# A change to a kernel

A Trainium2 kernel in raw Bass. Each change is traced through the code before it is run; then its result is given, and at the end why.

## The inputs

From the reference program:

~~~python
kernel_name = 'mk_seq_postln_d2_jaxref_r4_e9c903'
~~~

The reference program's inputs, by name, type and shape:

~~~text
L0_attn_x: float32 [8, 512, 256]
L0_attn_Wqkv: float32 [256, 768]
L0_attn_Wproj: float32 [256, 256]
L0_attn_bproj: float32 [256]
L0_attn_alpha: float32 [16]
L0_attn_beta: float32 [16]
L0_attn_gamma: float32 [16]
L0_attn_A: float32 [4, 32, 32]
L0_attn_Wphi1: float32 [4, 32, 16]
L0_attn_bphi1: float32 [4, 16]
L0_attn_Wphi2: float32 [4, 16, 4]
L0_attn_bphi2: float32 [4, 4]
L0_attn_Wpsi1: float32 [4, 32, 32]
L0_attn_bpsi1: float32 [4, 32]
L0_attn_ln_g: float32 [4, 32]
L0_attn_ln_b: float32 [4, 32]
L0_attn_Wpsi2: float32 [4, 32, 4]
L0_attn_bpsi2: float32 [4, 4]
L0_attn_mixing: float32 [4]
L0_attn_temp_scale: float32 []
L0_ffn_slot_query: float32 [1, 16, 256]
L0_ffn_d_Wq: float32 [256, 256]
L0_ffn_d_Wk: float32 [256, 256]
L0_ffn_d_Wv: float32 [256, 256]
L0_ffn_d_Wo: float32 [256, 256]
L0_ffn_d_bq: float32 [256]
L0_ffn_d_bk: float32 [256]
L0_ffn_d_bv: float32 [256]
L0_ffn_d_bo: float32 [256]
L0_ffn_c_Wq: float32 [256, 256]
L0_ffn_c_Wk: float32 [256, 256]
L0_ffn_c_Wv: float32 [256, 256]
L0_ffn_c_Wo: float32 [256, 256]
L0_ffn_c_bq: float32 [256]
L0_ffn_c_bk: float32 [256]
L0_ffn_c_bv: float32 [256]
L0_ffn_c_bo: float32 [256]
L0_ffn_e_ln_g: float32 [16, 256]
L0_ffn_e_ln_b: float32 [16, 256]
L0_ffn_e_W1: float32 [16, 256, 1024]
L0_ffn_e_b1: float32 [16, 1024]
L0_ffn_e_Wg: float32 [16, 256, 1024]
L0_ffn_e_bg: float32 [16, 1024]
L0_ffn_e_W2: float32 [16, 1024, 256]
L0_ffn_e_b2: float32 [16, 256]
L1_attn_Wq: float32 [256, 256]
L1_attn_Wk: float32 [256, 256]
L1_attn_Wv: float32 [256, 256]
L1_attn_Wo: float32 [256, 256]
L1_attn_gn_weight: float32 [256]
L1_attn_gn_bias: float32 [256]
L1_ffn_wqkv: float32 [2, 256, 1536]
L1_ffn_q_scale: float32 [2, 64]
L1_ffn_k_scale: float32 [2, 64]
L1_ffn_wo: float32 [2, 512, 256]
L1_ffn_ln_g: float32 [2, 256]
L1_ffn_ln_b: float32 [2, 256]
L1_ffn_w1: float32 [2, 256, 1364]
L1_ffn_b1: float32 [2, 1364]
L1_ffn_w2: float32 [2, 682, 256]
L1_ffn_b2: float32 [2, 256]
~~~

## The kernel

This version passes the check below. Parts that the changes do not touch are left out, as marked.

~~~python
import concourse.bass as bass
from concourse import mybir
from contextlib import ExitStack
F32 = mybir.dt.float32
BF16 = mybir.dt.bfloat16
ACT = mybir.ActivationFunctionType
ALU = mybir.AluOpType
AX = mybir.AxisListType
P = 128
SEQS, TOKENS, CH = 8, 512, 256
TILES = TOKENS // P
CHUNKS = CH // P
EPS = 1e-5
def split(ap, *sizes):
    names = "abcd"[:len(sizes)]
    return ap.rearrange(f"p ({' '.join(names)}) -> p {' '.join(names)}", **dict(zip(names, sizes)))
def spread(ap, shape):
    while len(ap.shape) < len(shape):
        ap = ap.unsqueeze(len(ap.shape))
    return ap.to_broadcast(list(shape))
# ... lines 21 to 25 left out
    def wait_ge(self, sem, value):
        if isinstance(sem, str):
            value += self.continues.get(sem, ("", 0))[1] if value else 0
            sem = self.s[sem]
        if value > self.seen.get(id(sem), 0):
            self.seen[id(sem)] = value
            self.e.wait_ge(sem, value)
class Chain:
    def __init__(self, sem):
        self.sem, self.n = sem, 0
    def up(self):
        self.n += 1
        return self.sem
class Ring:
    def __init__(self, banks, uses, counts):
        self.banks, self.place, self.uses, self.counts = banks, {u: n for n, u in enumerate(uses)}, uses, counts
    def bank(self, use):
        return self.banks[self.place[use] % len(self.banks)]
    def emptied(self, use):
        n = self.place[use] - len(self.banks)
        if n < 0:
            return None
        kind, unit, index = self.uses[n]
        name, per, first, step = self.counts[kind]
        return name, unit * per + index // step + first
class Columns:
    def __init__(self, arena, at, end):
        self.arena, self.at, self.end = arena, at, end
    def take(self, n):
        at = self.at
# ... lines 56 to 58 left out
UNITS, UNIT, HALF, HD1, H1 = 32, 4, 8, 16, 16
# ... lines 60 to 62 left out
def tasks1():
    at = {(u, t): [] for u in range(-LAG, UNITS) for t in range(TILES)}
    at[-1, 2].append(("gate", 0, 1))
    for k in range(2, 9):
        at[k // 2 - 1, 1 + 2 * (k % 2)].append(("gate", 0, k))
    for b in range(SEQS):
        at[b, 3].append(("bias", b, 0))
    for k in range(SEQS):
        if k + 1 < SEQS:
            for h in (0, 1):
                for side in (0, 1):
                    at[4 * k + 2 * h, side].append(("qk", 2 * k + 2 + h, side))
            if k:
                for t, step in enumerate(((4 * k + 1, 0), (4 * k + 1, 2), (4 * k + 1, 3), (4 * k + 3, 1))):
                    at[step].append(("v", k + 1, t))
        if k:
            b = k - 1
            at[4 * k, 0].append(("gather", b, 0))
            at[4 * k + 1, 1].append(("inverse", b, 0))
            at[4 * k + 2, 0].append(("scale", b, 0))
            at[4 * k + 2, 1].append(("scale", b, 1))
            for t, step in enumerate(((4 * k + 2, 3), (4 * k + 3, 0), (4 * k + 3, 2), (4 * k + 3, 3))):
                at[step].append(("proj", b, t))
            at[4 * k + 3, 3].append(("norm", b, 0))
            if k + 1 < SEQS:
# ... lines 88 to 107 stand in the diff
        self.whole = [r.take(2 * TOKENS) for _ in range(2)]
        self.parts = [split(r.take(3 * TOKENS // 2).bitcast(BF16), 3, TOKENS) for _ in range(2)]
        self.rows16 = [r.take(TOKENS // 2).bitcast(BF16) for _ in range(2)]
        values = [r.take(TILES * RUN)]
        self.ex = [split(r.take(UNIT * TOKENS), UNIT, TOKENS) for _ in range(3)]
        values.append(r.take(TILES * RUN))
        self.values = [split(v, TILES, RUN) for v in values]
# ... lines 115 to 123 left out
        self.factor = split(r.take(32), 4, SEQS)
        self.sums = [r.take(4 * TOKENS) for _ in range(2)]
        self.norm1 = [r.take(64) for _ in range(2)]
        here = r.at
        self.few, self.dens = r.take(64), r.take(4 * TOKENS)
        r.at = here
        g = r.take(16 + 9 * P)
        self.wqk = split(r.take(1024), CHUNKS, H1, 2 * HD1)
# ... lines 132 to 136 left out
        once = self.sums[1]
# ... lines 138 to 141 left out
        self.dens_dram = nc.dram_tensor("dens", (SEQS, 2, UNIT, 4 * TOKENS), F32).ap()
        self.at1 = tasks1()
        uses = []
        for u in range(-LAG, UNITS):
            for t in range(TILES):
                if shift_at(u, t):
                    uses.append(("shift", u + 1, 0))
                uses += [x for x in self.at1[u, t] if x[0] in MISC]
# ... lines 150 to 156 stand in the diff
            for t in range(TILES):
                yield u, t
    def bank1(self, use):
        return self.psum[:, (self.misc_early if use in self.misc_early.place else self.misc).bank(use)]
    def exp_bank1(self, k):
        late = (UNITS - LAG) * TILES * UNIT
        return 3 + k % 2 if k < late else (3, 4, 0, 1, 2)[(k - late) % 5]
    def tensor1(self, e, w):
# ... lines 165 to 167 left out
        before = None
        for u, t in self.steps1():
            for j in range(UNIT):
                n = u + LAG
                if n < UNITS:
# ... lines 173 to 175 left out
                    if k >= 3:
                        w.wait_ge("a_m", k - 2)
                    e.matmul(self.psum[:, k % 3], stack[0:STACK, 0, j, t * P:(t + 1) * P], stack[0:STACK, 1, j, :],
                             start=True, stop=True).then_inc(s["a_max"], 1)
                if u >= 0:
# ... lines 181 to 186 left out
                    elif late >= 2:
                        w.wait_ge("a_m", 4 * TILES * UNITS)
# ... lines 189 to 195 left out
            if shift_at(u, t):
                self.tensor1_task(e, w, "shift", u + 1, 0)
# ... lines 198 to 200 left out
        for kind, unit, index in TAIL:
# ... lines 202 to 205 left out
    def tensor1_values(self, e, w, u, t):
        s, b, g, k = self.s, u // 4, u % 4, u * TILES + t
        ex, v, bank = self.ex[k % 3], self.values[b % 2], self.psum[:, 5]
# ... lines 209 to 212 left out
        elif t == 0:
            w.wait_ge("a_out", u)
# ... lines 215 to 218 left out
    def tensor1_task(self, e, w, kind, unit, index):
# ... lines 220 to 222 left out
        if kind not in MISC:
            return
        use = (kind, unit, index)
        bank = self.bank1(use)
        if use in self.misc_early.place:
# ... lines 228 to 232 left out
        elif emptied and emptied[0] == "slot":
# ... lines 234 to 236 left out
        if kind == "qk":
# ... lines 238 to 249 left out
        elif kind == "shift":
# ... lines 251 to 255 left out
        elif kind == "proj":
            sums = self.sums[unit % 2]
            w.wait_ge("a_scale", 2 * unit + 2)
            w.wait_ge("l_wproj", 16)
            for g in range(2):
                at = 2 * g * TOKENS + index * P
                i = e.matmul(bank[:, 0:CH], sums[:, at:at + P], self.w1proj[:, g], start=g == 0, stop=g == 1)
            i.then_inc(s["a_proj"], 1)
        elif kind == "turn0" or kind == "turn1":
            c = 1 if kind == "turn1" else 0
            w.wait_ge("a_norm", unit + 1)
# ... lines 267 to 272 stand in the diff
            flat = lambda ap: ap.rearrange("p h s -> p (h s)")
            w.wait_ge("l_slot", 32)
            if index:
                w.wait_ge("s_blk", 1)
            for c in range(CHUNKS):
                for f in range(CHUNKS):
                    if index == 0:
                        i = e.matmul(bank[:, c * 16:c * 16 + 16], self.slot_w[0][:, f, c * P:(c + 1) * P], split(self.S("slotT"), CHUNKS, 16)[:, f], start=f == 0, stop=f == 1)
# ... lines 281 to 286 left out
        s, bank = self.s, self.psum[:, 5]
# ... lines 288 to 294 left out
    def tensor1_gate(self, e, w, k, bank):
        s, S = self.s, self.S
        ax, hid, phi, psi, dev, sq, rs, pg, psi2 = self.g_area
        qk = ax
        w.wait_ge("a_gated", GATE_IN[k])
        w.wait_ge("l_small", 16)
        if k == 1:
            i = e.matmul(bank[:, 0:P], S("a_phi1")[0:32], qk[0:32], start=True, stop=True)
        elif k == 2:
            i = e.matmul(bank[0:16, 0:P], S("a_phi2"), hid, start=True, stop=True)
        elif k == 3:
            i = e.matmul(bank[:, 0:P], S("a_A")[0:32], qk[0:32], start=True, stop=True)
# ... lines 307 to 314 left out
        elif k == 8:
            terms, place = split(psi2, 4, 4, SEQS), split(S("spread16"), 4, P)
            for j in range(4):
                i = e.matmul(split(bank[:, 0:32], 4, SEQS), place[0:16, j], terms[0:16, :, j, :], start=j == 0, stop=j == 3)
        i.then_inc(s["a_gate"], 1)
    def scalar1(self, e, w):
# ... lines 321 to 323 left out
        for u, t in self.steps1():
# ... lines 325 to 332 left out
            if shift_at(u, t):
# ... lines 334 to 337 left out
                e.activation(self.rows16[n % 2][0:ROWS * UNIT], self.bank1(("shift", n, 0))[0:ROWS * UNIT], ACT.Copy).then_inc(s["a_rows"], 1)
            for task in self.at1[u, t]:
                self.scalar1_task(e, w, *task)
        for kind, unit, index in TAIL:
# ... lines 342 to 345 left out
    def scalar1_task(self, e, w, kind, unit, index):
        s, S, bank = self.s, self.S, self.bank1((kind, unit, index)) if kind in MISC else None
        if kind == "qk":
# ... lines 349 to 352 left out
            elif n >= 2:
                w.wait_ge("a_cutv", n - 1)
            whole = self.whole[n % 2][:, 0:TOKENS]
            if index == 0:
                w.wait_ge("a_setup", 1)
                e.activation(whole, bank, ACT.Copy, scale=self.alpha[:, unit % 2:unit % 2 + 1]).then_inc(s["a_whole"], 1)
            else:
                e.activation(whole, bank, ACT.Copy).then_inc(s["a_whole"], 1)
        elif kind == "v":
# ... lines 362 to 365 left out
            e.activation(split(self.values[unit % 2][:, index, 16:RUN], H1, 32)[:, :, 0:HD1], split(bank[:, 0:CH], H1, HD1), ACT.Copy).then_inc(s["a_vr"], 1)
        elif kind == "turn1":
            w.wait_ge("a_put1", unit + 1)
            e.activation(self.xT[:, unit, 1, 1:], bank, ACT.Copy).then_inc(s["a_xTa"], 1)
        elif kind == "slot" and index == 1:
            w.wait_ge("s_mm", 2)
            e.activation(self.meet.rearrange("p a b -> p (a b)"), bank, ACT.Copy).then_inc(s["s_met"], 1)
        elif kind == "mean":
            w.wait_ge("x%d" % unit, 16)
            for c in range(CHUNKS):
                n = 2 * unit + c
                spare = self.ex[n // 4][:, n % 4] if n < 12 else split(self.sums[0], 4, TOKENS)[:, n % 4]
                i = e.activation(spare, self.xT[:, unit, c, 1:], ACT.Copy, scale=1.0 / TOKENS, accum_out=self.g_mean[:, c, unit:unit + 1])
# ... lines 379 to 383 left out
        elif kind == "gate":
# ... lines 385 to 394 left out
    def vector1(self, e, w):
        s, S = self.s, self.S
        own = self.own1 = Chain(s["a_dve"])
        w.wait_ge("l_keep", 16)
        e.tensor_scalar(self.alpha, S("a_alpha"), HD1 ** -0.5 / 0.72, None, ALU.mult).then_inc(s["a_setup"], 1)
        e.tensor_copy(self.ident16, self.ident).then_inc(own.up(), 1)
        first = EARLY1.index(("qk", 1, 0))
        for task in EARLY1[:first]:
            self.vector1_task(e, w, *task)
        self.vector1_setup(e, w)
        for task in EARLY1[first:]:
            self.vector1_task(e, w, *task)
        before = None
        for u, t in self.steps1():
            n = u + LAG
            for j in range(UNIT):
                if j == 2 and before is not None and before[1] == TILES - 1:
                    self.vector1_aside(e, w, before[0])
                if n < UNITS:
                    k = (n * TILES + t) * UNIT + j
                    w.wait_ge("a_max", k + 1)
                    e.tensor_reduce(split(self.maxima[n % 2][:, 0:16], TILES, UNIT)[:, t, j:j + 1], self.psum[:, k % 3], AX.X, ALU.max, negate=True).then_inc(s["a_m"], 1)
# ... lines 417 to 422 left out
        for kind, unit, index in TAIL:
# ... lines 424 to 428 left out
        s, S, own = self.s, self.S, self.own1
# ... lines 430 to 444 left out
    def vector1_aside(self, e, w, u):
# ... lines 446 to 449 left out
        e.tensor_copy(self.sums[b % 2][:, g * TOKENS:(g + 1) * TOKENS], self.psum[:, 5]).then_inc(s["a_out"], 1)
    def vector1_shift(self, e, w, n):
        s, own, g = self.s, self.own1, n % 4
        mx, rest = (split(self.maxima[n % 2][:, at:at + 16], TILES, UNIT) for at in (0, 16))
        out = self.shift16[g]
        w.wait_ge("a_m", 16 * (n + 1))
# ... lines 456 to 464 left out
    def vector1_task(self, e, w, kind, unit, index):
        s, own, bank = self.s, self.own1, self.bank1((kind, unit, index)) if kind in MISC else None
        if kind == "qk" and unit < 2:
            self.cut1(e, w, own, s["a_cutv"], unit, index)
        elif kind == "inverse":
            w.wait_ge("a_den_l", 16 * (unit + 1))
            e.reciprocal(self.few, self.few).then_inc(s["a_inv"], 1)
        elif kind == "scale":
            sums = self.sums[unit % 2]
            w.wait_ge("a_inv_l", 64 * (unit + 1))
            w.wait_ge("a_gated", 15)
            cols = [slice(g * TOKENS, (g + 1) * TOKENS) for g in (2 * index, 2 * index + 1)]
            for g in range(2):
                e.scalar_tensor_tensor(sums[:, cols[g]], sums[:, cols[g]], self.factor[:, 2 * index + g, unit:unit + 1], self.dens[:, cols[g]],
# ... lines 479 to 484 stand in the diff
            w.wait_ge("a_bias", unit + 1)
            e.tensor_tensor(x, x, bank[:, 0:CH], ALU.add).then_inc(s["a_x"], 1)
        elif kind == "norm":
            self.stats_of(e, w, "a_x", [4 * unit + t + 1 for t in range(TILES)], self.norm1[unit % 2], self.x_nat[:, unit], s["a_stat"])
        elif kind == "apply":
            w.wait_ge("a_rstd", unit + 1)
            self.normalise(e, self.norm1[unit % 2], self.x_nat[:, unit], s["a_norm"])
        elif kind == "turn0":
            w.wait_ge("a_put0", unit + 1)
            e.tensor_copy(self.xT[:, unit, 0, 1:], bank).then_inc(s["a_xTd"], 1)
        elif kind == "gate":
            self.vector1_gate(e, w, index, bank)
        elif kind == "slot" and index == 0:
# ... lines 498 to 502 left out
            for f in range(CHUNKS):
                i = e.tensor_tensor(self.q_blk[:, f], repeated(self.q_T[:, f], 16), spread(head_of[:, f], [P, 16, 16]), ALU.mult)
            i.then_inc(s["s_blk"], 1)
        elif kind == "slot" and index == 2:
# ... lines 507 to 521 left out
    def vector1_gate(self, e, w, k, bank):
        s, S, own, gated = self.s, self.S, self.own1, self.s["a_gated"]
# ... lines 524 to 537 left out
        elif k == 6:
            e.tensor_scalar(rs, bank[:, 0:P], 1.0 / 32, EPS, ALU.mult, ALU.add).then_inc(gated, 1)
            w.wait_ge(gated, 10)
            e.reciprocal(rs, sq).then_inc(own.up(), 1)
# ... lines 542 to 551 left out
        elif k == 8:
            e.scalar_tensor_tensor(self.factor, split(bank[:, 0:32], 4, SEQS), 1.0, spread(S("a_gamma"), [P, 4, SEQS]), ALU.add, ALU.mult).then_inc(gated, 1)
    def gpsimd1(self, e, w):
        s = self.s
        own = self.ownp1 = Chain(s["a_pool"])
# ... lines 557 to 561 left out
        w.wait_ge("a_cutv", 4)
# ... lines 563 to 575 left out
        for task in TAIL:
            self.gpsimd1_task(e, w, *task)
    def gpsimd1_task(self, e, w, kind, unit, index):
        s, own = self.s, self.ownp1
        if kind == "qk" and unit >= 2:
# ... lines 581 to 585 left out
        elif kind == "gather":
            w.wait_ge("a_out", 4 * unit + 4)
            w.wait_ge("a_gated", 15)
            if unit:
                w.wait_ge("a_inv_s", 16 * unit)
                w.wait_ge("a_scale", 2 * unit)
            for g in range(2):
                rows = split(self.sums[unit % 2][0 if g else HD1:P:32], 2, 2, TOKENS)[:, :, g]
                e.dma_start(split(self.dens_dram[unit, 0], 2, 2, TOKENS)[:, :, g], rows).then_inc(s["a_den_s"], 16)
            w.wait_ge("a_den_s", 32 * (unit + 1))
            e.dma_start(self.few, self.dens_dram[unit, 0].rearrange("j t -> (j t)").rearrange("(p n) -> p n", p=P)).then_inc(s["a_den_l"], 16)
        elif kind == "inverse":
            w.wait_ge("a_inv", unit + 1)
            e.dma_start(self.dens_dram[unit, 1].rearrange("j t -> (j t)").rearrange("(p n) -> p n", p=P), self.few).then_inc(s["a_inv_s"], 16)
            w.wait_ge("a_inv_s", 16 * (unit + 1))
            for j in range(4):
                e.dma_start(self.dens[32 * j:32 * j + 32], self.dens_dram[unit, 1, j:j + 1].to_broadcast([32, 4 * TOKENS])).then_inc(s["a_inv_l"], 16)
        elif kind == "norm":
            w.wait_ge("a_stat", unit + 1)
            self.rsqrt(e, w, self.norm1[unit % 2], s["a_rstd"])
    def sync1(self, e, w):
        s, n_before = self.s, 0
        self.load1(e, "x", 1, 2, 3, 4, 5, 6, 7)
        self.sync1_task(e, w, "qk", 0, 0)
        self.sync1_task(e, w, "qk", 0, 1)
        e.dma_start(self.wqk, split(self.dram["a_wqk"], CHUNKS, H1, 2 * HD1)).then_inc(s["l_wqk"], 16)
        self.fetch1(e, w, 0)
        self.fetch1(e, w, 1)
        self.sync1_task(e, w, "qk", 1, 0)
        self.sync1_task(e, w, "qk", 1, 1)
# ... lines 616 to 618 left out
        for u, t in self.steps1():
# ... lines 620 to 633 left out
            if t == 2 and u == 0:
                for k, name in enumerate(("d_Wq", "d_WkT")):
# ... lines 636 to 656 left out
    def sync1_task(self, e, w, kind, unit, index):
        s = self.s
        if kind != "qk":
            return
        n = 2 * unit + index
        if n < 4:
            w.wait_ge("a_cutv", n + 1)
# ... lines 664 to 666 left out
        to = self.stacks_dram[unit, index].rearrange("(n d) (h t) -> n (d h) t", d=HD1, h=HALF)
        if index == 0:
            runs = ((0, part[:, 0:3]), (3, part[:, 0:2]), (5, part[:, 0:1]))
        else:
            runs = ((0, repeated(part[:, 0], 3)), (3, repeated(part[:, 1], 2)), (5, part[:, 2:3]))
        for at, src in runs:
            e.dma_start(to[at:at + src.shape[1]].rearrange("n q t -> q n t"), src).then_inc(s["a_st%d" % index], 16)
H2, SLOTS2, EXPERTS, HIDDEN = 16, 16, 16, 1024
# ... lines 675 to 683 stand in the diff
            "h_mm", "h_v", "h_p", "h_hT", "h_zero", "q_mm", "q_x", "x_up", "x_act", "x_turn", "x_hidT", "x_down", "x_back", "x_mul", "x_out",
            "k_mm", "k_kv", "c_kb", "c_vb", "c_vo", "c_cp", "c_sc", "c_sub", "c_exp", "c_rden", "c_mul", "c_turn", "c_aT", "c_av", "c_x"]
    SEMS += ["l_e%d" % n for n in range(RING2)]
    CONTINUES = {"c_stat": ("a_stat", 8), "c_rstd": ("a_rstd", 8), "c_norm": ("a_rows", 32), "c_put0": ("a_put0", 8), "c_put1": ("a_put1", 8),
                 "c_xT0": ("a_whole", 32), "c_xT1": ("a_xTa", 8)}
    def layout2(self):
        r = Columns(self.arena, self.R, self.R + 11296)
# ... lines 691 to 696 left out
        self.wv_d = self.arena[:, wide:wide + 512 + HD1]
# ... lines 698 to 719 left out
        self.wo_d.append(split(self.arena[:, r.end:r.end + 512], 2, CH))
# ... lines 721 to 727 left out
    def tensor2_slot(self, e, w, n):
        s, ps, a, b, c = self.s, self.psum, n, n - 1, n - 2
        if n == 0:
            w.wait_ge("a_m", 512)
# ... lines 732 to 734 left out
        for t in range(2):
            if a < SEQS:
                w.wait_ge("a_xTa", a + 1)
                w.wait_ge("a_xTd", a + 1)
# ... lines 739 to 743 left out
            if 0 <= b < SEQS:
# ... lines 745 to 749 left out
                for k in range(TILES):
                    i = e.transpose(ps[:, 2 + t, k * P:(k + 1) * P], split(self.work2[b % 2][:, 0:1024], 2, TOKENS)[:, t, k * P:(k + 1) * P], self.ident)
                i.then_inc(s["s_turn"], 1)
        if c >= 0:
            w.wait_ge("s_aT", 2 * c + 2)
            w.wait_ge("a_out", 32)
# ... lines 756 to 762 left out
    def tensor2_queries(self, e, w, units):
        for unit in units:
            b, f = QUERIES[unit]
# ... lines 766 to 770 left out
    def tensor2(self, e, w):
# ... lines 772 to 775 left out
        w.wait_ge("a_out", 32)
# ... lines 777 to 789 left out
        for c in range(CHUNKS):
            i = e.transpose(ps[:, 2, c * P:(c + 1) * P], self.h2[:, c * P:(c + 1) * P], self.ident)
        i.then_inc(s["h_mm"], 1)
        w.wait_ge("h_v", 2)
        for c in range(CHUNKS):
            i = e.transpose(ps[:, 5, c * P:(c + 1) * P], self.o2[:, c * P:(c + 1) * P], self.ident)
# ... lines 796 to 801 left out
        for q in range(4):
# ... lines 803 to 819 left out
            for n in range(2):
                if q:
                    w.wait_ge("x_hidT", 2 * (q - 1) + n + 1)
                for f in range(4):
                    i = e.transpose(ps[:, 4 + n, f * P:(f + 1) * P], self.u2[:, (4 * n + f) * P:(4 * n + f + 1) * P], self.ident)
# ... lines 825 to 838 left out
            for c in range(CHUNKS):
                i = e.transpose(ps[:, 6, 256 + c * P:256 + (c + 1) * P], self.tmp2[:, c * P:(c + 1) * P], self.ident)
            i.then_inc(s["x_down"], 1)
        w.wait_ge("x_out", 5)
        for n, name in enumerate(("c_Wk", "c_Wv")):
# ... lines 844 to 848 left out
        for n in range(SEQS + 4):
            a, c, d = n, n - 2, n - 4
            if 0 <= c < SEQS:
                w.wait_ge("c_mul", c + 1)
                for pair in range(2):
                    bank = self.bank2(w, "pT%d" % pair, c)
                    for t in (2 * pair, 2 * pair + 1):
                        for f in range(CHUNKS):
                            at = (2 * (t % 2) + f) * P
                            i = e.transpose(bank[:, at:at + P], self.s2[c % 3][:, (2 * t + f) * P:(2 * t + f + 1) * P], self.ident)
# ... lines 859 to 884 left out
            if 0 <= d < SEQS:
                w.wait_ge("c_norm", d + 1)
                for k in range(CHUNKS):
                    bank = self.bank2(w, "turn%d" % k, d)
                    for t in range(TILES):
                        i = e.transpose(bank[:, t * P:(t + 1) * P], self.x_nat[:, d, t, k * P:(k + 1) * P], self.ident)
                    i.then_inc(s["c_put%d" % k], 1)
# ... lines 892 to 899 stand in the diff
        if place >= 2:
            kind, unit = uses[place - 2]
            w.wait_ge(*{"vo": ("c_cp", unit + 1), "pT0": ("c_aT", 2 * unit + 1), "pT1": ("c_aT", 2 * unit + 2), "turn0": ("c_xT0", unit + 1), "turn1": ("c_xT1", unit + 1)}[kind])
        return self.psum[:, 4 + place % 2]
    @property
    def uses2(self):
        uses = []
        for n in range(SEQS + 4):
            uses += [("pT0", n - 2), ("pT1", n - 2)] * (0 <= n - 2 < SEQS) + [("vo", n)] * (n < SEQS) + [("turn0", n - 4), ("turn1", n - 4)] * (0 <= n - 4)
# ... lines 909 to 922 left out
    def scalar2_queries(self, e, w, units):
        for unit in units:
            b, f = QUERIES[unit]
            w.wait_ge("q_mm", unit + 1)
            e.activation(self.query(b)[:, f], self.psum[:, 7], ACT.Identity, bias=self.S("c_bq")[:, f:f + 1]).then_inc(self.s["q_x"], 1)
    def scalar2(self, e, w):
        s, ps = self.s, self.psum
        self.scalar2_queries(e, w, range(FIRST_QUERIES))
        hidT = split(self.hid2, 8, P)
        for q in range(4):
            for which, out in enumerate((self.u2, self.g2)):
# ... lines 934 to 946 left out
        for n in range(SEQS + 4):
# ... lines 948 to 959 left out
            if 0 <= f < SEQS:
                w.wait_ge("c_rstd", f + 1)
                small, x = self.norm2[f % 2], self.x_nat[:, f]
                for t in range(TILES):
                    i = e.activation(x[:, t], x[:, t], ACT.Identity, scale=small[:, 32 + t:33 + t], bias=small[:, 44 + t:45 + t])
# ... lines 965 to 979 left out
    def vector2_slot(self, e, w, n):
# ... lines 981 to 1000 left out
        if a < SEQS:
            own = self.own1
            for t in range(2):
                w.wait_ge("s_exp", 2 * a + t + 1)
                e.reciprocal(st[:, 8 + t:9 + t], st[:, 4 + t:5 + t]).then_inc(own.up(), 1)
                w.wait_ge(own.sem, own.n)
                e.tensor_scalar(work[:, t], work[:, t], st[:, 8 + t:9 + t], None, ALU.mult).then_inc(s["s_norm"], 1)
    def vector2(self, e, w):
        s, S, ps, own = self.s, self.S, self.psum, self.own1
        o, h, tmp, st = self.o2, self.h2, self.tmp2, self.st2
        w.wait_ge("s_turn", 2 * SEQS)
        e.tensor_tensor(o, S("d_bo"), S("slot"), ALU.add).then_inc(own.up(), 1)
        w.wait_ge("h_mm", 1)
        e.tensor_tensor(self.headsT, split(ps[:, 6], 4, P), spread(S("d_bv"), [P, 4, P]), ALU.add).then_inc(s["h_v"], 1)
        e.tensor_copy(self.chosen[0:EXPERTS], spread(self.ident[0:EXPERTS, 0:EXPERTS], [EXPERTS, EXPERTS, 32])).then_inc(own.up(), 1)
# ... lines 1016 to 1053 left out
        for n, (bias, scale) in enumerate((("c_bk", 0.25), ("c_bv", 1.0))):
            w.wait_ge("k_mm", n + 1)
            for f in range(CHUNKS):
                i = e.tensor_scalar(self.kvT[:, n, f], ps[:, n, f * P:(f + 1) * P], S(bias)[:, f:f + 1], scale, ALU.add, ALU.mult)
            i.then_inc(s["k_kv"], 1)
        w.wait_ge("k_kv", 2)
        for f in range(CHUNKS):
            kb = split(self.kvT[:, 0, f], SEQS, SLOTS2).unsqueeze(2).to_broadcast([P, SEQS, 2, SLOTS2])
            i = e.tensor_tensor(split(self.kblk[:, f].rearrange("p b c -> p (b c)"), SEQS, 2, SLOTS2), kb, spread(repeated(S("pair_of"), SEQS), [P, SEQS, 2, SLOTS2]), ALU.mult)
        i.then_inc(s["c_kb"], 1)
        for n in range(SEQS + 2):
            a, b, c = n, n - 1, n - 2
            if 0 <= b < SEQS:
# ... lines 1067 to 1070 left out
                e.reciprocal(rden, den).then_inc(s["c_rden"], 1)
            if a < SEQS:
# ... lines 1073 to 1079 left out
                e.tensor_tensor(x.rearrange("p (g r s) -> p r g s", r=4, s=SLOTS2), scores, spread(split(mx, 4, 16), [P, 4, 16, SLOTS2]), ALU.subtract).then_inc(s["c_sub"], 1)
# ... lines 1081 to 1090 left out
    def gpsimd2(self, e, w):
        s, st, own = self.s, self.st2, self.ownp1
# ... lines 1093 to 1102 left out
        for n in range(SEQS + 2):
            if n < SEQS:
                x = split(self.s2[n % 3][:, 0:1024], 64, SLOTS2)
                w.wait_ge("c_rden", n + 1)
                e.tensor_tensor(x, x, spread(self.s2[n % 3][:, 1152:1216], [P, 64, SLOTS2]), ALU.mult).then_inc(s["c_mul"], 1)
# ... lines 1108 to 1117 left out
    def gpsimd2_values(self, e, w, b):
        w.wait_ge("k_kv", 2)
        for f in range(CHUNKS):
            vb = split(self.kvT[:, 1, f], SEQS, SLOTS2)[:, b]
            i = e.tensor_tensor(split(self.vblk[b][:, f], 8, SLOTS2), repeated(vb, 8), spread(self.S("head_at"), [P, 8, SLOTS2]), ALU.mult)
        i.then_inc(self.s["c_vb"], 1)
    def sync2(self, e, w):
# ... lines 1125 to 1135 left out
        w.wait_ge("a_xTd", SEQS)
        w.wait_ge("a_xTa", SEQS)
# ... lines 1138 to 1141 left out
        for n, name in enumerate(("e_b1", "e_bg")):
# ... lines 1143 to 1150 left out
    def expert2(self, e, o):
        m, x = ORDER2[o]
        e.dma_start(self.ring2[o % RING2], self.dram[m][x]).then_inc(self.s["l_e%d" % (o % RING2)], 16)
H3, HD3 = 8, 32
SLOTS3 = SEQS + 3
class Block3:
    SEMS = ["l_r", "l_decay"]
# ... lines 1158 to 1164 stand in the diff
    def layout3(self):
        ring = Columns(self.arena, self.ring2_at, self.R + 22336)
        self.wq3, self.wkv3, self.wo3 = split(ring.take(512), CHUNKS, CH), split(ring.take(1024), CHUNKS, 2 * CH), split(ring.take(512), CHUNKS, CH)
        self.decay3 = [split(ring.take(1024), CHUNKS, TOKENS) for _ in range(2)]
        low = Columns(self.arena, self.R, self.R + 8224)
        self.a3 = [split(low.take(4 * TOKENS), 4, TOKENS) for _ in range(2)]
        self.qk3 = [split(r.take(2048), 2, CHUNKS, TOKENS) for r in (low, ring)]
# ... lines 1172 to 1179 left out
        for n in range(SLOTS3):
            uses += [("q", n, 0), ("q", n, 1), ("k", n, 0), ("k", n, 1), ("nat", n, 0), ("nat", n, 1)] * (n < SEQS)
            uses += [("turn0", n - 3, 0), ("turn1", n - 3, 0)] * (0 <= n - 3 < SEQS - 3)
        self.ring3 = Ring([0, 1], uses, {
            "turn0": ("r_xTb", 1, 1, 1), "turn1": ("r_xTa", 1, 1, 1), "q": ("r_qk", 4, 1, 1), "k": ("r_qk", 4, 3, 1), "nat": ("r_vn", 2, 1, 1)})
# ... lines 1185 to 1188 left out
    def tensor3_last(self, e, w):
# ... lines 1190 to 1200 left out
        w.wait_ge("r_a", 8 * SEQS)
# ... lines 1202 to 1206 left out
        w.wait_ge("r_mean", SEQS)
# ... lines 1208 to 1212 left out
    def tensor3_slot(self, e, w, n):
# ... lines 1214 to 1234 left out
        if b is not None:
            self.tensor3_y(e, w, b, 1)
            w.wait_ge("r_a", 8 * b + 8)
# ... lines 1238 to 1257 left out
        bank = self.bank3(w, kind, b, g)
# ... lines 1259 to 1263 left out
        bank = self.bank3(w, "nat", b, pair)
# ... lines 1265 to 1269 left out
    def tensor3_keys(self, e, w, b, g):
        w.wait_ge("r_qk", 4 * b + 3 + g)
        bank = self.psum[:, 2 + g]
        for t in range(TILES):
            i = e.transpose(bank[:, t * P:(t + 1) * P], self.qk3[b % 2][:, 1, g, t * P:(t + 1) * P], self.ident)
        i.then_inc(self.s["r_kt"], 1)
    def tensor3_state(self, e, w, b, g):
# ... lines 1277 to 1279 left out
        w.wait_ge("r_a", 8 * b + 4)
        bank = self.psum[:, 2 + g]
# ... lines 1282 to 1284 left out
    def tensor3_own(self, e, w, b, g):
        qk = self.qk3[b % 2]
        w.wait_ge("r_qk", 4 * b + 4)
# ... lines 1288 to 1292 left out
        elif g == 0:
            w.wait_ge("r_kn", 2 * b + 2)
            w.wait_ge("r_mean", b)
            if b >= 2:
                w.wait_ge("r_x", 2 * (b - 1))
        else:
            w.wait_ge("r_a", 8 * b + 4)
            w.wait_ge("r_mask", 2 * b + 2)
        for t in range(TILES):
            cols = slice(t * P, (t + 1) * P)
            for j in range(4):
                r = slice(32 * j, 32 * j + 32)
                i = e.matmul(self.psum[:, 2 + j, cols], qk[r, 1, g, cols], qk[r, 0, g, cols], start=True, stop=True)
        i.then_inc(self.s["r_own"], 1)
    def tensor3_y(self, e, w, b, g):
        qk, vn, a, s3, bank = self.qk3[b % 2], self.vn3[b % 2], self.a3[g], self.state3[g], self.psum[:, 6 + g]
# ... lines 1309 to 1314 left out
        w.wait_ge("r_a", 8 * b + 4 * g + 4)
        for t in range(1, TILES):
            cols = slice(t * P, (t + 1) * P)
            e.matmul(bank[:, cols], s3[:, t - 1], qk[:, 0, g, cols], start=t == 1, stop=False, skip_group_check=True)
        for t in range(TILES):
            cols = slice(t * P, (t + 1) * P)
            for j in range(4):
                i = e.matmul(bank[32 * j:32 * j + 32, cols], vn[:, t, g * P + 32 * j:g * P + 32 * j + 32], a[:, j, cols],
                             start=False, stop=True, skip_group_check=True)
        i.then_inc(self.s["r_y"], 1)
    def tensor3_stat(self, e, w, b):
        w.wait_ge("r_sq", 2 * b + 2)
# ... lines 1327 to 1333 left out
        yn, bank = self.yn3[b % 2], self.psum[:, 5 if last else 4 + pair]
# ... lines 1335 to 1342 left out
    def tensor3_turn(self, e, w, b, c):
# ... lines 1344 to 1354 left out
        for t in range(TILES):
            i = e.transpose(bank[:, t * P:(t + 1) * P], self.x_nat[:, b, t, c * P:(c + 1) * P], self.ident)
# ... lines 1357 to 1367 left out
    def scalar3_norm(self, e, w, b):
        small, x = self.norm3[b % 2], self.x_nat[:, b]
        w.wait_ge("r_rstd", b + 1)
        for t in range(TILES):
            i = e.activation(x[:, t], x[:, t], ACT.Identity, scale=small[:, 32 + t:33 + t], bias=small[:, 44 + t:45 + t])
        i.then_inc(self.s["r_norm"], 1)
    def scalar3_heads(self, e, w, b):
        for g in range(2):
# ... lines 1376 to 1378 left out
            e.activation(self.yn3[b % 2][:, g], self.psum[:, 6 + g], ACT.Identity, scale=self.st3[:, g, 14:15], bias=self.st3[:, g, 16:17]).then_inc(self.s["r_yn"], 1)
# ... lines 1380 to 1422 left out
        x, bank = self.x_nat[:, b, 2 * pair:2 * pair + 2], 5 if b == SEQS - 1 else 4 + pair
# ... lines 1424 to 1451 left out
    def vector3_decay(self, e, w, kind, b, g):
# ... lines 1453 to 1457 left out
        e.tensor_tensor(self.qk3[b % 2][:, side, g], self.psum[:, self.ring3.bank((kind, b, g))], self.decay3[side][:, g], ALU.mult).then_inc(self.s["r_qk"], 1)
    def vector3_state(self, e, w, b, g):
# ... lines 1460 to 1462 left out
        e.tensor_tensor(self.state3[g], split(self.psum[:, 2 + g, 0:3 * P], 3, P), repeated(self.S("same_head32"), 3), ALU.mult).then_inc(self.s["r_mask"], 1)
    def vector3_own(self, e, w, b, g):
# ... lines 1465 to 1467 left out
        for j in range(4):
            e.tensor_tensor(split(self.a3[g][:, j], TILES, P), split(self.psum[:, 2 + j], TILES, P), repeated(self.S("causal"), TILES), ALU.mult).then_inc(self.s["r_a"], 1)
    def vector3_sums(self, e, w, b, g):
        own, st = self.own1, self.st3[:, g]
# ... lines 1472 to 1476 left out
        e.scalar_tensor_tensor(st[:, 7:8], st[:, 6:7], st[:, 6:7], st[:, 7:8], ALU.mult, ALU.add).then_inc(self.s["r_sq"], 1)
    def vector3_mean(self, e, w, b):
        own, st = self.own1, self.st3
        w.wait_ge("r_stat", b + 1)
        e.tensor_scalar(st[:, :, 8:10], split(self.psum[:, 2, 0:4], 2, 2), 1.0 / HD3, None, ALU.mult).then_inc(self.s["r_mean"], 1)
        w.wait_ge("r_mean", b + 1)
# ... lines 1483 to 1486 left out
        own, st, S = self.own1, self.st3, self.S
# ... lines 1488 to 1507 left out
        own, small = self.ownp1, self.norm3[b % 2]
# ... lines 1509 to 1514 left out
    def gpsimd3_state(self, e, w, b, g):
        own, s3 = self.ownp1, self.state3[g]
        w.wait_ge("r_mask", 2 * b + g + 1)
# ... lines 1518 to 1521 left out
        own, st = self.ownp1, self.st3
# ... lines 1523 to 1526 left out
    def sync3(self, e, w):
# ... lines 1528 to 1532 left out
        for n, name in enumerate(("decay_q", "decay_k")):
# ... lines 1534 to 1540 left out
PARTS_MLP = [
    [[(4, "gate", 5)], [(4, "lin", 1)], [(4, "lin", 2), (0, "shift", 0)], [(4, "lin", 3)]],
    [[(5, "lin", 5)], [(5, "lin", 4), (1, "hT", 0)], [(1, "hT", 1), (5, "down", 0)], [(5, "down", 1)]],
    [[], [(6, "down", 2), (6, "down", 3)], [(2, "gate", 0)], [(2, "gate", 1)]],
    [[(3, "gate", 2)], [(3, "lin", 0), (7, "back", 0)], [(7, "back", 1), (3, "gate", 3)], [(3, "gate", 4)]]]
PARTS_LAST = {(1, 2): [("shift", 0)], (1, 4): [("hT", 0), ("hT", 1)]}
LIN_AT = (0, 1, 2, 3, 5, 4)
def mlp_pieces(slot, part):
    found = []
    for since, kind, index in PARTS_MLP[(slot - MLP_FIRST) % MLP_STEP][part - 1]:
        m = (slot - MLP_FIRST - since) // MLP_STEP
        if m == MLPS - 1 and kind in ("shift", "hT"):
            continue
        if 0 <= m < (SEQS if kind == "back" else MLPS):
            found.append((m, kind, index))
    return found + [(MLPS - 1, kind, index) for kind, index in PARTS_LAST.get((slot - MLP_STEP * (MLPS - 1) - MLP_FIRST, part), ())]
def halves_before(i):
    return i - -(-i // TILES)
class Block4:
    SEMS = ["m_shifted", "l_wqk4", "l_wv4", "l_wo4", "l_w1", "l_w2", "l_rot", "t_qa", "t_rn", "m_hTa", "m_gelu", "m_half", "m_hp", "m_gate", "m_lin", "m_w2", "t_o"]
    CONTINUES = {
# ... lines 1562 to 1566 left out
        "t_rden": ("a_xTd", 8), "t_pTd": ("s_add", 16), "t_x": ("a_x", 48), "t_norm": ("s_norm", 16), "m_stat": ("a_stat", 24), "m_norm": ("a_norm", 8),
        "m_hTd": ("s_neg", 16), "m_hid": ("k_kv", 2), "m_xw": ("s_gath", 8), "m_yTd": ("x_out", 5), "f_add": ("a_m", 544), "f_stat": ("a_prep", 32),
        "f_norm": ("a_out", 48), "m_rstd": ("a_rstd", 24), "m_bias": ("c_mul", 8), "f_rstd": ("s_bias", 8), "t_rotary": ("a_cutp", 44)}
    def layout4(self):
# ... lines 1571 to 1590 left out
        for n in range(SLOTS4):
            b, c = n - 1, n - 2
            for part in (1, 2, 3, 4):
                if part == 1 and 0 <= b < TILES4:
                    uses += [("q", b, 0), ("k", b, 0)]
                uses += [(kind, m, index) for m, kind, index in mlp_pieces(n, part) if kind != "shift" and (kind != "down" or index % 2 == 0)]
# ... lines 1597 to 1603 left out
    def emptied4(self, w, kind, m, index):
        place = self.ring4.place[kind, m, index] - 4
        if place < 0:
            return
        kind, m, index = self.ring4.uses[place]
        w.wait_ge(*{
            "q": ("t_qp", m + 1), "k": ("t_kT", m + 1), "s": ("t_max", 4 * m + index + 1), "w": ("t_pTa" if index % 2 else "t_pTd", 2 * m + index // 2 + 1),
            "back": ("m_yTa" if index else "m_yTd", m + 1), "hT": ("m_hTa" if index else "m_hTd", m + 1), "down": ("m_xw", 2 * m + index // 2 + 1),
            "gate": ("m_gelu", 6 * m + index + 1), "lin": ("m_hid", 6 * m + LIN_AT[index % len(LIN_AT)] + 1)}[kind])
# ... lines 1613 to 1686 left out
    def tensor4_turn(self, e, w, i, side):
        bank = self.bank4("qk"[side], i, 0)
        self.emptied4(w, "qk"[side], i, 0)
# ... lines 1690 to 1693 left out
        for pair in range(PAIRS):
            at = side * 512 + pair * P
            k = e.transpose(bank[:, pair * P:(pair + 1) * P], self.work4[i % 2][:, at:at + P], self.ident)
# ... lines 1697 to 1713 left out
    def tensor4_weights(self, e, w, i, pair):
        windows = (0, 1) if i % TILES else (1,)
        bank = split(self.bank4("w", i, pair), 2, 2, P)
# ... lines 1717 to 1722 left out
        for hh in range(2):
            for n in windows:
                k = e.transpose(bank[:, hh, n], pr[:, 2 * pair + hh, n * P:(n + 1) * P], self.ident)
        k.then_inc(self.s["t_pT"], 1)
    def tensor4_attend(self, e, w, i):
        first = i % TILES == 0
# ... lines 1729 to 1731 left out
        if not first:
            w.wait_ge("t_x", i)
        for pair in range(PAIRS):
# ... lines 1735 to 1739 left out
            if first:
# ... lines 1741 to 1744 left out
            for hh in range(2):
                for half, (bank, n) in enumerate(((5, 1), (2, 0))):
# ... lines 1747 to 1749 left out
            for hh in range(2):
                for half, (bank, n) in enumerate(((5, 0), (2, 1))):
# ... lines 1752 to 1764 left out
    def tensor4_mlp(self, e, w, slot, part):
        s = self.s
        for m, kind, index in mlp_pieces(slot, part):
# ... lines 1768 to 1794 left out
            else:
# ... lines 1796 to 1799 left out
                for c in range(CHUNKS):
# ... lines 1801 to 1803 left out
                    for half in range(2):
                        rows, cols = slice(64 * half, 64 * half + 64), slice(256 * half, 256 * half + 256)
                        i = e.matmul(bank[rows, 0:256], weights[:, c, 0:64], self.hT[:, c, cols], start=c == 0, stop=c == 1, skip_group_check=True)
                i.then_inc(s["m_gate" if kind == "gate" else "m_lin"], 1)
# ... lines 1808 to 1847 left out
        at, pr, rden = 0 if i % TILES else P, split(self.probs[i % 2][:, 0:2048], H4, 2 * P), self.probs[i % 2][:, 2064:2072]
# ... lines 1849 to 1870 left out
        at = 0 if i % TILES else P
# ... lines 1872 to 1879 left out
        at = 0 if i % TILES else 1
# ... lines 1881 to 1884 left out
    def scalar4_mlp(self, e, w, slot, part):
        s, S = self.s, self.S
        for m, kind, index in mlp_pieces(slot, part):
# ... lines 1888 to 1894 left out
            elif kind == "hT" and index:
                w.wait_ge("m_hp", 2 * m + 2)
                w.wait_ge("l_late", 16)
                e.activation(self.hT[:, 1], bank, ACT.Identity, bias=S(f"l_b{l}")[:, 1:2], scale=S(f"l_g{l}")[:, 1:2]).then_inc(s["m_hTa"], 1)
# ... lines 1899 to 1949 left out
    def vector4_divide(self, e, w, i):
        at = 0 if i % TILES else P
# ... lines 1952 to 1954 left out
        e.reciprocal(rden, den).then_inc(self.s["t_rden"], 1)
# ... lines 1956 to 1961 left out
        at, rn = 0 if i % TILES else P, self.work4[i % 2][:, 2064:2072]
# ... lines 1963 to 2007 left out
    def vector4_scale(self, e, w, i):
# ... lines 2009 to 2012 left out
        e.tensor_tensor(x, x, spread(work[:, 2072:2080], [P, H4, HD4]), ALU.mult).then_inc(self.s["t_norm"], 1)
    def vector4_weights(self, e, w, i, pair):
        b4 = split(self.bank4("w", i, pair), 2, 2, P)
        at = 0 if i % TILES else 1
# ... lines 2017 to 2021 left out
        s, S, own = self.s, self.S, self.own1
# ... lines 2023 to 2031 left out
        for m, kind, index in mlp_pieces(slot, part):
# ... lines 2033 to 2067 left out
        s, own, b, some = self.s, self.own1, m % SEQS, slice(2 * pair, 2 * pair + 2)
# ... lines 2069 to 2095 left out
        s, own, work = self.s, self.ownp1, self.work4[n % 2]
# ... lines 2097 to 2111 left out
        for at, scales in ((0, rot[:, 1024:1152]), (512, rot[:, 1152:1280])):
# ... lines 2113 to 2200 left out
class Program(Block1, Block2, Block3, Block4):
# ... lines 2202 to 2205 left out
    def build(self):
# ... lines 2207 to 2210 left out
        with ExitStack() as ctx:
# ... lines 2212 to 2214 left out
            self.psum = ctx.enter_context(nc.psum_tensor("banks", [P, 8, 512], F32))
# ... lines 2216 to 2232 left out
        self.ident = self.S("identity")
# ... lines 2234 to 2239 left out
        group, at, n = self.small_at[name]
# ... lines 2241 to 2280 left out
        stats, mv, own = split(small[:, 0:24], TILES, 6), split(small[:, 24:32], TILES, 2), self.own1
# ... lines 2282 to 2289 left out
        own, mv = self.ownp1, split(small[:, 24:32], TILES, 2)
# ... lines 2291 to 2344 left out
def _layouts(inp):
    import numpy as np
    I = {k: np.asarray(v) for k, v in inp.items()}
    A = {k[8:]: v for k, v in I.items() if k.startswith("L0_attn_")}
    D = {k[7:]: v for k, v in I.items() if k.startswith("L0_ffn_")}
    R = {k[8:]: v for k, v in I.items() if k.startswith("L1_attn_")}
    L = {k[7:]: v for k, v in I.items() if k.startswith("L1_ffn_")}
# ... lines 2352 to 2395 left out
    small["slot"] = np.tile(D["slot_query"][0], (8, 1))
# ... lines 2397 to 2409 left out
    for l in range(2):
# ... lines 2411 to 2423 left out
        qk = np.stack([L["q_scale"][l], L["k_scale"][l]])
# ... lines 2425 to 2431 left out
    at, groups = {}, {}
# ... lines 2433 to 2436 left out
        at[n] = (group, sum(q.shape[1] for q in parts), a.shape[1])
# ... lines 2438 to 2451 left out
~~~

## The check

Each version is built for the chip and then run in the instruction-level simulator with its race detector on. The run must end, and the outputs must be finite and agree with the reference within bounds. A version can fail by a data race, a semaphore race, a deadlock, NaN or inf, wrong values, a read of memory that it has not written, or a refusal by the build. The simulator fills memory that was never written with NaN and refuses most reads of bytes that still belong to an earlier tile.

## Change 1, to the kernel above

~~~diff
--- before.py
+++ after.py
@@ -88,20 +88,23 @@
                 at[4 * k + 4, 0].append(("apply", b, 0))
                 at[4 * k + 4, 1].append(("turn0", b, 0))
                 at[4 * k + 4, 3].append(("turn1", b, 0))
+    for g, (first, second) in enumerate((((30, 0), (30, 1)), ((30, 2), (30, 3)), ((31, 1), (31, 2)))):
+        at[first].append(("dent", SEQS - 1, g))
+        at[second].append(("denb", SEQS - 1, g))
     for n, step in enumerate(((3, 0), (3, 2), (3, 3))):
         at[step].append(("slot", 0, n))
     return at
 GATE_IN, GATE_OUT = (1, 2, 3, 4, 5, 6, 8, 12, 14), (2, 3, 4, 5, 6, 7, 9, 13, 15)
 EARLY1 = [("qk", 0, 0), ("mean", 0, 0), ("mean", 1, 0), ("qk", 0, 1), ("mean", 2, 0), ("qk", 1, 0), ("mean", 3, 0), ("qk", 1, 1), ("v", 0, 0), ("v", 0, 1),
           ("mean", 4, 0), ("v", 0, 2), ("v", 0, 3), ("mean", 5, 0), ("v", 1, 0), ("v", 1, 1), ("mean", 6, 0), ("v", 1, 2), ("v", 1, 3), ("mean", 7, 0), ("gate0", 0, 0)]
-MISC = ("qk", "v", "shift", "gate", "slot", "proj", "turn0", "turn1")
+MISC = ("qk", "v", "shift", "gate", "slot", "proj", "turn0", "turn1", "dent", "denb")
 def shift_at(u, t):
     return 0 <= u + 1 < UNITS and t == (1 if u >= 0 else 0)
 class Block1:
     SEMS = ["a_made_p", "a_setup", "a_max", "a_exp", "a_av", "a_shift", "a_qk", "a_v", "a_proj", "a_put0", "a_put1", "a_gate", "a_e", "a_whole", "a_vr",
             "a_rows", "a_xTa", "a_m", "a_prep", "a_out", "a_scale", "a_x", "a_xTd", "a_cutv", "a_cutp", "a_gated", "a_inv", "a_stat", "a_rstd", "a_norm", "a_bias",
             "a_dve", "a_pool", "a_st0", "a_st1", "a_fetch0", "a_fetch1", "a_fetch2", "a_fetch3", "a_shl0", "a_shl1", "a_shl2", "a_shl3", "a_sho0", "a_sho1",
-            "a_den_s", "a_den_l", "a_inv_s", "a_inv_l"]
+            "a_den_s", "a_den_l", "a_inv_s", "a_inv_l", "a_dt", "a_db", "a_dx"]
     def layout1(self):
         nc, r = self.nc, Columns(self.arena, self.R, self.END)
         self.w1qkv = split(r.take(1536), CHUNKS, 3, CH)
@@ -150,7 +153,8 @@
         uses += [x for x in TAIL if x[0] in MISC]
         self.misc = Ring([7, 6], uses, {
             "qk": ("a_whole", 2, 1, 1), "v": ("a_vr", 4, 1, 1), "shift": ("a_rows", 1, 1, 1), "gate": ("a_gated", 0, 1, 1), "slot": ("slot", 0, 0, 1),
-            "proj": ("a_x", 4, 1, 1), "turn0": ("a_xTd", 1, 1, 1), "turn1": ("a_xTa", 1, 1, 1)})
+            "proj": ("a_x", 4, 1, 1), "turn0": ("a_xTd", 1, 1, 1), "turn1": ("a_xTa", 1, 1, 1),
+            "dent": ("a_inv", 0, 1, SEQS), "denb": ("a_dx", 0, 1, 1)})
         self.misc_early = Ring([7, 6, 5], [x for x in EARLY1 if x[0] in MISC], self.misc.counts)
     def steps1(self):
         for u in range(-LAG, UNITS):
@@ -267,6 +271,18 @@
             for t in range(TILES):
                 i = e.transpose(bank[:, t * P:(t + 1) * P], self.x_nat[:, unit, t, c * P:(c + 1) * P], self.ident)
             i.then_inc(s["a_put%d" % c], 1)
+        elif kind == "dent":
+            w.wait_ge("a_out", 4 * unit + index + 1)
+            for t in range(TILES):
+                at = index * TOKENS + t * P
+                i = e.matmul(bank[:, 4 * t:4 * t + 4], self.sums[unit % 2][:, at:at + P], self.ident[:, (0 if index % 2 else HD1):P:32], start=True, stop=True)
+            i.then_inc(s["a_dt"], 1)
+        elif kind == "denb":
+            w.wait_ge("a_inv", SEQS + index)
+            for t in range(TILES):
+                at = index * TOKENS + t * P
+                i = e.transpose(bank[:, t * P:(t + 1) * P], self.dens[:, at:at + P], self.ident)
+            i.then_inc(s["a_db"], 1)
         elif kind == "gate":
             self.tensor1_gate(e, w, index, bank)
         elif kind == "slot":
@@ -479,6 +495,21 @@
                                        ALU.mult, ALU.mult).then_inc(own.up(), 1)
             w.wait_ge(own.sem, own.n)
             e.tensor_tensor(sums[:, cols[0]], sums[:, cols[0]], sums[:, cols[1]], ALU.add).then_inc(s["a_scale"], 1)
+        elif kind == "dent":
+            w.wait_ge("a_dt", index + 1)
+            w.wait_ge("a_inv_s", 16 * unit)
+            few = self.few[:, 16 * index:16 * index + 16]
+            e.reciprocal(few, bank[:, 0:16]).then_inc(own.up(), 1)
+            w.wait_ge(own.sem, own.n)
+            e.tensor_copy(split(self.dens[:, index * TOKENS:(index + 1) * TOKENS], 4 * TILES, 32), spread(few, [P, 4 * TILES, 32])).then_inc(s["a_inv"], 1)
+        elif kind == "denb":
+            cols = [self.sums[unit % 2][:, g * TOKENS:(g + 1) * TOKENS] for g in (index - 1, index)]
+            w.wait_ge("a_db", index + 1)
+            w.wait_ge("a_out", 4 * unit + index + 1)
+            e.scalar_tensor_tensor(cols[1], cols[1], self.factor[:, index, unit:unit + 1], bank, ALU.mult, ALU.mult).then_inc(s["a_dx"], 1)
+            if index % 2:
+                w.wait_ge("a_dx", index + 1)
+                e.tensor_tensor(cols[0], cols[0], cols[1], ALU.add).then_inc(s["a_scale"], 1)
         elif kind == "proj":
             x = self.x_nat[:, unit, index]
             w.wait_ge("a_proj", 4 * unit + index + 1)
@@ -675,9 +706,8 @@
 RING2, EARLY2 = 10, 6
 ORDER2 = [(m, 4 * q + j) for q in range(4) for m in ("e_W1", "e_Wg", "e_W2") for j in range(4)]
 QUERIES = [(b, f) for b in range(SEQS) for f in range(CHUNKS)]
-TAIL = [("gather", 7, 0), ("apply", 6, 0), ("s", 0, 0), ("turn0", 6, 0), ("turn1", 6, 0), ("s", 1, 0), ("inverse", 7, 0), ("s", 2, 0), ("s", 3, 0), ("scale", 7, 0), ("scale", 7, 1),
-        ("proj", 7, 0), ("proj", 7, 1), ("proj", 7, 2), ("proj", 7, 3), ("norm", 7, 0), ("s", 4, 0), ("apply", 7, 0), ("s", 5, 0), ("turn0", 7, 0), ("turn1", 7, 0),
-        ("s", 6, 0), ("s", 7, 0), ("s", 8, 0), ("s", 9, 0)]
+TAIL = [("apply", 6, 0), ("s", 0, 0), ("dent", 7, 3), ("turn0", 6, 0), ("turn1", 6, 0), ("denb", 7, 3), ("s", 1, 0), ("proj", 7, 0), ("proj", 7, 1), ("proj", 7, 2), ("proj", 7, 3),
+        ("norm", 7, 0), ("s", 2, 0), ("apply", 7, 0), ("s", 3, 0), ("turn0", 7, 0), ("turn1", 7, 0), ("s", 4, 0), ("s", 5, 0), ("s", 6, 0), ("s", 7, 0), ("s", 8, 0), ("s", 9, 0)]
 FIRST_QUERIES = 4
 class Block2:
     SEMS = ["l_slot", "l_dw", "l_cw", "l_eb", "s_mm", "s_blk", "s_met", "s_con", "s_sc", "s_turn", "s_take", "s_add", "s_neg", "s_norm", "s_gath", "s_exp", "s_aT", "s_bias",
@@ -892,8 +922,7 @@
             if n == SEQS + 1:
                 self.tensor3_slot(e, w, 0)
     def queries_in(self, q, place):
-        unit = FIRST_QUERIES + 4 * q + place
-        return (unit,) if unit < len(QUERIES) else ()
+        return (FIRST_QUERIES + 3 * q + place,) if place < 3 else ()
     def bank2(self, w, kind, unit):
         uses = self.uses2
         place = uses.index((kind, unit))
@@ -1158,7 +1187,7 @@
     CONTINUES = {
         "r_pq": ("a_qk", 32), "r_nat": ("a_v", 32), "r_kt": ("a_exp", 512), "r_st": ("a_shift", 32), "r_own": ("a_av", 128), "r_y": ("a_max", 512), "r_stat": ("a_gate", 9),
         "r_wo": ("a_proj", 32), "r_put0": ("a_put0", 16), "r_put1": ("a_put1", 16),
-        "r_qk": ("a_m", 512), "r_mask": ("a_out", 32), "r_a": ("a_scale", 16), "r_sq": ("a_cutv", 4), "r_mean": ("a_inv", 8),
+        "r_qk": ("a_m", 512), "r_mask": ("a_out", 32), "r_a": ("a_scale", 16), "r_sq": ("a_cutv", 4), "r_mean": ("a_inv", 11),
         "r_var": ("a_setup", 1), "r_yn": ("a_e", 512), "r_coef": ("s_con", 1), "r_x": ("a_x", 32), "r_sn": ("a_stat", 16), "r_norm": ("s_met", 1),
         "r_vn": ("a_vr", 32), "r_kn": ("q_x", 16), "r_xTa": ("a_xTa", 16), "r_xTb": ("a_whole", 40),
         "r_cum": ("a_cutp", 28), "r_rs": ("a_bias", 8), "r_rstd": ("a_rstd", 16)}
~~~

### Trace

1. Hunks in order.
- `tasks1`: adds `dent`/`denb` for sequence 7, g = 0, 1, 2, at steps (30,0)/(30,1), (30,2)/(30,3), (31,1)/(31,2). `MISC` gains both, so they take PSUM banks 7/6.
- `SEMS`: adds `a_dt`, `a_db`, `a_dx`.
- `Ring` counts: `dent` emptied by `a_inv` = index+8, `denb` by `a_dx` = index+1.
- `tensor1_task`: `dent` extracts four rows of `sums[1]` by identity matmul. `denb` transposes `dens`.
- `vector1_task`: `dent` writes `few` and `dens`. `denb` scales `sums[1]` and adds pairs.
- `TAIL`: gather/inverse/scale 7 removed, `dent`/`denb` index 3 added, slots moved.
- `queries_in`: 3 per q in place of 4.
- `r_mean` base 8 -> 11.

2. Lists with several entries: (30,0) = scale(6,0), dent0. (30,1) = scale(6,1), denb0. (30,2) = dent1. (30,3) = proj(6,0), denb1. (31,0) = proj(6,1). (31,1) = dent2. (31,2) = proj(6,2), denb2. (31,3) = proj(6,3), norm(6,0). The engines walk the same lists. Scalar and GpSimd have no visible branch for the new kinds.

3. Arithmetic of `dent`. Output [token, 4t+j] is `sums[1][off+32j, token]`. The moving operand `self.ident[:, off:P:32]` has columns 16,48,80,112 for even g and 0,32,64,96 for odd g, four each. The old gather used `sums[0 if g else HD1:P:32]`, the same rows. The 128 partitions contract with zeros elsewhere. Could NaN in another row poison it? All 128 rows of `sums` feed the old proj contraction too, so they have to be finite there as well. Operands are SBUF fp32 and the output is PSUM, legal for TensorE.

4. Each of the four matmuls has `start=True` in one bank. The Trainium skill's PSUM page says such a start clears the written bits of the bank, not the data. Nothing accumulates, so columns 0..15 keep their values. Vector reads only `bank[:, 0:16]`, all written.

5. `few[:, 4t+j]` is the reciprocal. `dens[p, 512g+(4t+j)*32+r]` copies it, shapes [P,16,32] on both sides. Transposing block t gives `bank[32j+r, 128t+token]` = 1/den of head j, which is what the DMA broadcast to `dens[32*j:32*j+32]` gave. `denb` uses `factor[:, index, unit]`, equal to the old `2*index+g`. It takes one PSUM and one SBUF tensor, which VectorE allows. `reciprocal` reads one PSUM input.

6. The slice for index 0: `cols` is built for g in (-1, 0), so `self.sums[1][:, -512:0]` is formed. Is it used? Only `if index % 2` touches `cols[0]`, so no instruction reads it. Whether the builder refuses to form an empty or negative slice is not printed; it stays open as a risk of refusal.

7. Data order of `dens`. scale(6,0) reads columns 0:1024 after `a_inv_l` 448, which covers all loads of sequence 6, and then waits on `own`. dent0 and dent1 write 0:1024 later on Vector. scale(6,1) at (30,1) reads 1024:2048 and waits on `own`; dent2 at (31,1) and dent3 write there later. PE reads g's columns only after `a_inv` >= 8+g. Closed.

8. Order of `few`. Its last foreign reader is the store DMA of inverse(6). dent waits `a_inv_s` 16*7 = 112, the full seven stores. The load of `few` for sequence 6 completed before that sequence's reciprocal. The reciprocal-to-copy dependency has `w.wait_ge(own.sem, own.n)`, needed because the VectorE page says the DRAIN does not protect a same-engine read after a write. Closed.

9. Order of `sums[1]`. dent g on PE waits `a_out` 29+g. denb g writes the columns after `a_db` g+1; PE's denb follows PE's dent in order, and also `a_inv`, which needed `a_dt` g+1. denb1 waits `a_dx` 2 before adding columns 0 and 1; denb3 waits `a_dx` 4. Closed.

10. Totals. `a_inv`: inverse 0..6 gives 7, dents give 8, 9, 10, 11. Thus denb's `SEQS + index` is right for index 0 (8) and 3 (11), and the base 11 for `r_mean` agrees. `a_scale`: 14 after scale(6,1), 15 at denb1, 16 at denb3; proj(7) needs 16, and `r_a` keeps base 16. Proj(6) needs 14. Each of these is raised by Vector alone; `a_dt` and `a_db` by PE alone.

11. Ring by hand: ..., turn1(5), shift30, dent0, shift31, denb0, dent1, proj60, denb1, proj61, dent2, proj62, denb2, proj63, dent3, turn0(6), turn1(6), denb3, proj70...
dent0 waits on turn1(5), `a_xTa` 6. denb0 waits on dent0, `a_inv` 8. dent1 on shift31, `a_rows` 32. proj60 on denb0, `a_dx` 1. denb1 on dent1, `a_inv` 9. dent2 on denb1, `a_dx` 2. dent3 on denb2, `a_dx` 3. turn1(6) on dent3, `a_inv` 11. denb3 on turn0(6), `a_xTd` 7. proj70 on turn1(6), `a_xTa` 7; proj71 on denb3, `a_dx` 4. Does `a_inv` come after the bank is read? It follows the reciprocal and its own wait, so yes. No bank is refilled under a reader.

12. Deadlock in the loop? dent0 at (30,0) needs aside(28), done at Vector (29,0). dent1 at (30,2) needs aside(29), at (30,0). dent2 at (31,1) needs aside(30), at (31,0). Vector blocks in dent g until PE reaches the same step; PE does not need later Vector work for that. PE values for unit 31 wait `a_out` 31, and Vector reaches aside(30) after denb1 and proj60, which PE lists at (30,3), earlier than step (31,0). No cycle.

13. Tail. dent3 needs `a_out` 32, aside(31). Its place is in left-out lines; the old Pool queue waited for 32 at the head of its tail. If it precedes the Vector tail there is no cycle. Order: apply6, s0, dent3, turns, denb3, s1, proj. The turns are interleaved among the s slots in both versions, so banks 7 and 6 are shared the same way as far as printed. Slots 0..3 formerly ran before scale(7), so work buffers of slots 0 and 1 beside live `dens`/`sums` are no new overlap. s7 still follows turn1(7).

14. Removed blocks. gather/inverse 7 took `a_den_s`, `a_den_l`, `a_inv_s`, `a_inv_l` to one sequence more. Printed waits on these belong to units 0..6, plus dent's 112. A hidden wait at the old total would hang, but none is printed. Later readers of `dens` memory gated by `a_scale` 16 are covered, since it follows `a_db` 4. Pool's `a_out` 32 wait goes with gather(7). In the printed tail Pool only has norm(7), guarded by `a_stat` 8.

15. `queries_in`: q = 0..3, place 0..2 gives 4..6, 7..9, 10..12, 13..15, the same twelve units in order. `q_x` still totals 16, so `r_kn` agrees. Production now extends into q = 3, before the cross-attention loop. The callers' places are left out; if place 2 is called, all units are covered.

16. Weighing. Values, counts, bank turnover and order all close. The riskiest new access is the Vector write of `few`/`dens` over sequence 6's data, closed by `w.wait_ge("a_inv_s", 16 * unit)` and scale's `own` wait. What remains is the unused `-512:0` slice, a possible hidden wait on an old total, and query timing; none is shown to fail. The forecast is a pass.

Verdict before the run: it passes the check (chance of passing: 75 in 100).

### Result

The version failed with a data race.

~~~text
PsumBankConflict: PSUM bank conflict (core 0): DVE READ(banks) and the earlier PE WRITE(banks) both use PSUM bank 6, partitions 0-31, and nothing orders them: the earlier instruction is PE instruction #1991 and engine DVE is only synchronized with PE instructions through #1983.
Prior Instruction I-3362 :  PE Matmult out=[dt.float32@banks_set+3456:[[4096, 128], [1, 128]]] in=[dt.float32@arena_set+16418:[[53184, 128], [1, 128]], dt.float32@arena_set+7040:[[53184, 128], [1, 128]]] start_tensor_calc=True stop_tensor_calc=True is_transpose=True tile_size=(128, 128) tile_position=(0, 0)  update:S[a_put1]++1
Current Instruction I-19170 : DVE Reciprocal wait:S[a_dt]>=4 out=[dt.float32@arena_set+49872:[[53184, 128], [1, 16]]] in=[dt.float32@banks_set+3072:[[4096, 128], [1, 16]]]  update:S[a_dve]++1
~~~

## Trying a fix

The Reciprocal waiting for `a_dt` >= 4 is Vector's `dent` 3; it reads bank 6, columns 0 to 15. PE #1991, which raises `a_put1`, is the last transpose of `("turn1", 6, 0)`, two uses later in the two-bank ring: four matmuls end at #1983, then come four transposes each of `turn0` and `turn1`. `Ring.emptied` unpacks name, per, first, step and returns `unit * per + index // step + first`. The new `"dent": ("a_inv", 0, 1, SEQS)` therefore gives 3 // 8 + 0 + 1 = 1, long since reached, where `dent` 3 raises `a_inv` to 11. The count needed is index + 8: first and step are swapped. The three earlier `dent` uses are hidden by `denb`'s own wait for `SEQS + index`. Mending the entry covers every `dent`; an extra wait in `turn1` would leave the table wrong.

~~~diff
--- before.py
+++ after.py
@@ -155,5 +155,5 @@
             "qk": ("a_whole", 2, 1, 1), "v": ("a_vr", 4, 1, 1), "shift": ("a_rows", 1, 1, 1), "gate": ("a_gated", 0, 1, 1), "slot": ("slot", 0, 0, 1),
             "proj": ("a_x", 4, 1, 1), "turn0": ("a_xTd", 1, 1, 1), "turn1": ("a_xTa", 1, 1, 1),
-            "dent": ("a_inv", 0, 1, SEQS), "denb": ("a_dx", 0, 1, 1)})
+            "dent": ("a_inv", 0, SEQS, 1), "denb": ("a_dx", 0, 1, 1)})
         self.misc_early = Ring([7, 6, 5], [x for x in EARLY1 if x[0] in MISC], self.misc.counts)
     def steps1(self):
~~~

`turn1` of sequence 6 now waits for `a_inv` >= 11, raised by the copy that follows the Reciprocal through the `own` wait, so bank 6 has been read by then. Vector reaches `dent` 3 before its turns and needs only `a_dt` 4, which PE raises earlier, so no cycle arises. The totals 8 to 11 match inverse 0 to 6 plus four dents. A left-out wait on an old total, or the moved queries, could still hold a second fault. Chance of passing: 85 in 100.

The patched version passed the check.

The run bears out the swapped fields: with the one entry changed, the conflict is gone and the patched version passes; it was not run on a chip. The patch cures the fault, since `turn1` of sequence 6 now waits for the copy behind the read. It gives up only PE's freedom to run those transposes ahead of that copy. The feared left-out wait and the moved queries brought no failure.

## Why change 1 failed

The deciding rule is in `Ring.emptied` and the `name, per, first, step` order that it unpacks: a bank may be refilled only after a wait that covers its last reader. For `dent` that count is raised by the copy behind the Reciprocal. PE had already waited for 10 in `denb` 2, so `w.wait_ge` emits nothing for a threshold of 1. Before the change no `dent` stood in the ring: the sums of sequence 7 were gathered from SBUF by DMA.

A chip could be harmed. The Trainium skill's PSUM page says TensorE and VectorE on one bank and quadrant at once collide. Even without an overlap in time, turn1's first transpose could replace columns 0 to 15 before they are read (not run).

The trace in hindsight. Step 1 misread the new entry: "`dent` emptied by `a_inv` = index+8". Step 11 built on it: "turn1(6) on dent3, `a_inv` 11". The fields were taken as intended instead of being put through `emptied`. The neighbouring `denb` tuple `(0, 1, 1)` hides the swap, because its `first` and `step` are equal.

Step 11's sequence of uses is right, and so is its remark that `a_inv` comes after the read; the threshold is wrong. Its "denb0 waits on dent0, `a_inv` 8" and "denb1 on dent1, `a_inv` 9" held only through the wait in the `denb` branch, not through the ring. Dent 3 alone is followed in its bank by a use without such a wait. "No bank is refilled under a reader" was therefore false, and so was step 16's claim that "bank turnover" closes. Step 13's "banks 7 and 6 are shared the same way" was false too: `dent` 3 and `denb` 3 join the tail, and turn1(6) now refills the bank of `dent` 3. Step 6's open risk about the unused slice did not occur, since the build went through. In the patched version the ring gives the counts that steps 1 and 11 assumed.

To carry over. When a new use joins a bank ring through a table of counts, put each new tuple through the formula by field position for its first and last index. Then check whether the next user of that bank has any other wait on the reader.
